# A change to a kernel

A Trainium2 kernel in Tile for eight cores. Each change is traced through the code before it is run; then its result is given, and at the end why.

## The inputs

From the reference program:

~~~python
kernel_name = 'mk_seq_preln_d1_jaxref_r4_4055ed'
~~~

The reference program's inputs, by name, type and shape, before any split over the cores:

~~~text
L0_attn_x: bfloat16 [2, 1024, 512]
L0_attn_Wq: bfloat16 [512, 512]
L0_attn_bq: bfloat16 [512]
L0_attn_Wk: bfloat16 [512, 512]
L0_attn_bk: bfloat16 [512]
L0_attn_Wv: bfloat16 [512, 512]
L0_attn_bv: bfloat16 [512]
L0_attn_Wo: bfloat16 [512, 512]
L0_attn_bo: bfloat16 [512]
L0_ffn_gate_w: bfloat16 [1408, 512]
L0_ffn_up_w: bfloat16 [1408, 512]
L0_ffn_down_w: bfloat16 [512, 1408]
L0_ffn_gate_s: bfloat16 [1408]
L0_ffn_up_s: bfloat16 [1408]
L0_ffn_down_s: bfloat16 [512]
~~~

## The kernel

This version passes the check below. Lines that stand in the diff are not repeated here, as marked.

~~~python
# ... lines 1 to 19 stand in the diff
        "L0_attn_bk": (g4,),
        "L0_attn_Wv": (g4, None),
        "L0_attn_bv": (g4,),
        "L0_attn_Wo": (r8, None),
        "L0_ffn_gate_w": (r8, None),
        "L0_ffn_up_w": (r8, None),
        "L0_ffn_down_w": (r8, None),
        "L0_ffn_gate_s": (r8,),
        "L0_ffn_up_s": (r8,),
        "L0_ffn_down_s": (r8,),
    }
def _tables():
    half = 16
    inv = 1.0 / 10000.0 ** (np.arange(half, dtype=np.float32) / np.float32(half))
    t = np.arange(1024, dtype=np.float32)
    fr = t[None, :] * inv.astype(np.float32)[:, None]
    cos, sin = np.cos(fr), np.sin(fr)
    c = np.zeros((128, 1024), np.float32)
    s = np.zeros((128, 1024), np.float32)
    for p in range(128):
# ... lines 40 to 50 stand in the diff
    x = ins["L0_attn_x"]
    cs_np, cst_np = _tables()
    cs_d = nc.inline_tensor(cs_np, name="rope_tables")
    cst_d = nc.inline_tensor(cst_np, name="perm_tables")
    with (
        tc.sbuf_pool(name="w", bufs=1) as wp,
        tc.sbuf_pool(name="work", bufs=2) as kp,
# ... lines 58 to 349 stand in the diff
~~~

## The check

Each version is built for the chip and then run in the instruction-level simulator with its race detector on. The run must end, and the outputs must be finite and agree with the reference within bounds. A version can fail by a data race, a semaphore race, a deadlock, NaN or inf, wrong values, a read of memory that it has not written, or a refusal by the build. The simulator fills memory that was never written with NaN and refuses most reads of bytes that still belong to an earlier tile. Tile gives a tile its slot at its first write; tiles of one tag take their slots in the order in which the code first writes them, while other ready work may be reordered; a deadlock over slots is found when the kernel is built.

## Change 1, to the kernel above

~~~diff
--- before.py
+++ after.py
@@ -1,19 +1,22 @@
 import numpy as np
 import ml_dtypes
 from concourse import mybir, bass
+from concourse.libnrt import PhysicalAddress, get_dma_mask_from_physical, logical_to_physical_core_id
+from concourse.kernels.custom_comms.operand import DstId, remote_transfer
 AF = mybir.ActivationFunctionType
 ALU = mybir.AluOpType
-AX = mybir.AxisListType
 BF = mybir.dt.bfloat16
 F32 = mybir.dt.float32
 I32 = mybir.dt.int32
+POOL = mybir.EngineType.Pool
 R8 = [list(range(8))]
 SCALE = 1.0 / float(np.sqrt(32.0))
 EPS = 1e-5
 def input_shard_spec():
-    g4 = ("core_a", "core_b")
+    g4 = ("core_b", "hbm")
     r8 = ("core_a", "core_b", "hbm")
     return {
+        "L0_attn_x": ("core_a", g4, None),
         "L0_attn_Wq": (g4, None),
         "L0_attn_bq": (g4,),
         "L0_attn_Wk": (g4, None),
@@ -40,11 +43,36 @@
         i = (p % 32) // 2
         c[p] = cos[i]
         s[p] = -sin[i] if p % 2 == 0 else sin[i]
-    cs = np.stack([c[:, :512], s[:, :512], c[:, 512:], s[:, 512:]], 1)
+    par = lambda a, k: a.reshape(128, 4, 2, 128)[:, :, k, :].reshape(128, 512)
+    cs = np.stack([par(c, 0), par(s, 0), par(c, 1), par(s, 1)], 1)
     ident = np.eye(128, dtype=np.float32)
     swap = ident[np.arange(128) ^ 1]
-    cst = np.stack([ident, swap], 1)
+    mask = np.where(np.arange(128)[:, None] > np.arange(128)[None, :], -1e30, 0.0)
+    cst = np.stack([ident, swap, mask], 1)
     return cs.astype(ml_dtypes.bfloat16), cst.astype(ml_dtypes.bfloat16)
+def _phys(arm, rank):
+    logical = arm.logical - arm.logical % 8 + rank
+    return logical_to_physical_core_id(logical, arm.node_id_4 & 1, trn_type="TRN2")
+def _p2p(cc, arm, ranks, dsts, srcs, sem, per):
+    transfers, taken = [], 0
+    for rank, dst, src in zip(ranks, dsts, srcs):
+        to = _phys(arm, rank)
+        free = get_dma_mask_from_physical(arm.pa.phys, to) & ~taken
+        mine = [e for e in range(16) if free >> e & 1][:per]
+        assert len(mine) == per
+        mask = sum(1 << e for e in mine)
+        taken |= mask
+        pa = PhysicalAddress.from_phys(to)
+        transfers.append(
+            remote_transfer(
+                dst_ids=[DstId(rid=pa.rid, pnc=pa.pnc)], dma_engine_mask=mask, remote_sem=sem.sem, src=src, dst=dst
+            )
+        )
+    cc.remote_dma_fused(transfers)
+PACKS = [
+    [[(0, 0)], [(0, 1), (0, 3)], [(0, 2), (1, 1)], [(1, 0), (1, 2)]],
+    [[(1, 0)], [(1, 1), (1, 3)], [(1, 2), (0, 2)], [(0, 0)], [(0, 1), (0, 3)]],
+]
 def kernel(tc, ins, outs):
     nc = tc.nc
     out = outs[0]
@@ -58,292 +86,276 @@
         tc.psum_pool(name="psS", bufs=2) as psS,
         tc.psum_pool(name="psB", bufs=4) as psB,
     ):
-        cst = wp.tile([128, 2, 128], BF, name="cst")
-        nc.scalar.dma_start(out=cst[:], in_=cst_d[:])
-        ident = cst[:, 0, :]
-        swap = cst[:, 1, :]
-        pid = nc.sync.partition_id()
-        xb0 = nc.sync.snap((pid % 2) * 1024)
-        xf = x[:, :, :].rearrange("b s h -> (b s) h")
-        xt = [wp.tile([128, 2, 512], BF, name=f"xt{i}") for i in range(4)]
-        for i in range(4):
-            nc.sync.dma_start(
-                out=xt[i][:],
-                in_=xf[bass.ds(xb0 + i * 256, 256), :].rearrange("(a p) h -> p a h", p=128),
-            )
+        xa = [wp.tile([128, 4, 4, 128], BF, name=f"xa{c}") for c in range(2)]
+        wo_e = wp.tile([128, 8, 4, 64], BF, name="wo_e")
+        g_e = wp.tile([128, 4, 8, 176], BF, name="g_e")
+        u_e = wp.tile([128, 4, 8, 176], BF, name="u_e")
+        d_e = wp.tile([128, 8, 11, 64], BF, name="d_e")
+        recv = [wp.tile([128, 4, 128], BF, name=f"recv{c}") for c in range(2)]
+        ye = [[wp.tile([128, 8, 256], BF, name=f"ye{c}{k}") for k in range(2)] for c in range(2)]
+        xt = wp.tile([128, 2, 512], BF, name="xt")
+        cst = wp.tile([128, 3, 128], BF, name="cst")
         wqkv = wp.tile([128, 3, 512], BF, name="wqkv")
-        for i, n in enumerate(["Wk", "Wq", "Wv"]):
-            nc.scalar.dma_start(out=wqkv[:, i, :], in_=ins["L0_attn_" + n][:, :])
         cs = [wp.tile([128, 2, 512], BF, name=f"cs{i}") for i in range(2)]
-        nc.scalar.dma_start(out=cs[0][:], in_=cs_d[:, 0:2, :])
-        bcol = wp.tile([128, 2], BF, name="bcol")
-        nc.gpsimd.dma_start(out=bcol[:, 0:1], in_=ins["L0_attn_bk"][:].unsqueeze(1))
-        nc.gpsimd.dma_start(out=bcol[:, 1:2], in_=ins["L0_attn_bq"][:].unsqueeze(1))
-        bvr = wp.tile([128, 128], BF, name="bvr")
-        nc.gpsimd.dma_start(out=bvr[:], in_=ins["L0_attn_bv"][:].unsqueeze(0).partition_broadcast(128) if False else ins["L0_attn_bv"][:].partition_broadcast(128))
-        nc.scalar.dma_start(out=cs[1][:], in_=cs_d[:, 2:4, :])
         gsh = wp.tile([88, 2, 512], BF, name="gsh")
         ush = wp.tile([88, 2, 512], BF, name="ush")
         dsh = wp.tile([64, 1408], BF, name="dsh")
         osh = wp.tile([64, 512], BF, name="osh")
-        gus = wp.tile([88, 2, 2], BF, name="gus")
-        dss = wp.tile([64, 1], BF, name="dss")
-        nc.scalar.dma_start(out=osh[:], in_=ins["L0_attn_Wo"][:, :])
-        nc.scalar.dma_start(out=gsh[:], in_=ins["L0_ffn_gate_w"][:, :].rearrange("(a p) h -> p a h", p=88))
-        nc.scalar.dma_start(out=ush[:], in_=ins["L0_ffn_up_w"][:, :].rearrange("(a p) h -> p a h", p=88))
-        nc.scalar.dma_start(out=dsh[:], in_=ins["L0_ffn_down_w"][:, :])
-        nc.gpsimd.dma_start(out=gus[:, 0, :], in_=ins["L0_ffn_gate_s"][:].rearrange("(a p) -> p a", p=88))
-        nc.gpsimd.dma_start(out=gus[:, 1, :], in_=ins["L0_ffn_up_s"][:].rearrange("(a p) -> p a", p=88))
-        nc.gpsimd.dma_start(out=dss[:], in_=ins["L0_ffn_down_s"][:].unsqueeze(1))
-        bor = wp.tile([128, 512], BF, name="bor")
-        nc.gpsimd.dma_start(out=bor[:], in_=ins["L0_attn_bo"][:].partition_broadcast(128))
-        xs0 = nc.sync.snap(pid * 64)
-        xs = []
+        rows = wp.tile([1, 1536], BF, name="rows")
         for c in range(2):
-            t = wp.tile([128, 512], BF, name=f"xs{c}")
-            for b in range(2):
-                nc.sync.dma_start(
-                    out=t[b * 64:(b + 1) * 64, :],
-                    in_=xf[bass.ds(xs0 + (b * 1024 + c * 512), 64), :],
-                )
-            xs.append(t)
-        def rstd_of(var, n, name):
-            ve = kp.tile([128, n], F32, name="ve", tag=name + "ve")
-            nh = kp.tile([128, n], F32, name="nh", tag=name + "nh")
-            yi = kp.tile([128, n], I32, name="yi", tag=name + "yi")
-            y = kp.tile([128, n], F32, name="y", tag=name + "y")
-            t = kp.tile([128, n], F32, name="t", tag=name + "t")
+            nc.sync.dma_start(out=xt[:, c, :], in_=x[0, c * 128:(c + 1) * 128, :])
+        nc.scalar.dma_start(out=cst[:], in_=cst_d[:])
+        for i, n in enumerate(["Wk", "Wq", "Wv"]):
+            (nc.scalar if i < 2 else nc.sync).dma_start(out=wqkv[:, i, :], in_=ins["L0_attn_" + n][:, :])
+        row_at = {}
+        at = 0
+        for n, w in (("attn_bk", 128), ("attn_bq", 128), ("attn_bv", 128), ("ffn_gate_s", 176), ("ffn_up_s", 176), ("ffn_down_s", 64), ("attn_bo", 512)):
+            row_at[n] = rows[0:1, at:at + w]
+            nc.gpsimd.dma_start(out=rows[0:1, at:at + w], in_=ins["L0_" + n][:].unsqueeze(0))
+            at += w
+        nc.sync.dma_start(out=osh[:], in_=ins["L0_attn_Wo"][:, :])
+        nc.sync.dma_start(out=gsh[:], in_=ins["L0_ffn_gate_w"][:, :].rearrange("(a p) h -> p a h", p=88))
+        nc.sync.dma_start(out=cs[0][:], in_=cs_d[:, 0:2, :])
+        nc.sync.dma_start(out=ush[:], in_=ins["L0_ffn_up_w"][:, :].rearrange("(a p) h -> p a h", p=88))
+        nc.sync.dma_start(out=cs[1][:], in_=cs_d[:, 2:4, :])
+        nc.sync.dma_start(out=dsh[:], in_=ins["L0_ffn_down_w"][:, :])
+        ident, swap, mask = cst[:, 0, :], cst[:, 1, :], cst[:, 2, :]
+        ones = wp.tile([1, 128], BF, name="ones")
+        nc.vector.memset(ones[:], 1.0)
+        def rstd_of(var, name):
+            ve = kp.tile([128, 1], F32, name="ve", tag=name + "ve")
+            nh = kp.tile([128, 1], F32, name="nh", tag=name + "nh")
+            yi = kp.tile([128, 1], I32, name="yi", tag=name + "yi")
+            y = kp.tile([128, 1], F32, name="y", tag=name + "y")
+            t = kp.tile([128, 1], F32, name="t", tag=name + "t")
             nc.vector.tensor_scalar(out=ve[:], in0=var, scalar1=EPS, scalar2=None, op0=ALU.add)
             nc.vector.tensor_scalar(out=nh[:], in0=var, scalar1=EPS, scalar2=-0.5, op0=ALU.add, op1=ALU.mult)
             nc.vector.tensor_scalar(out=yi[:], in0=ve[:].bitcast(I32), scalar1=1, scalar2=None, op0=ALU.logical_shift_right)
             nc.vector.tensor_scalar(out=y[:].bitcast(I32), in0=yi[:], scalar1=-1.0, scalar2=float(0x5F3759DF), op0=ALU.mult, op1=ALU.add)
             for _ in range(3):
-                nc.vector.tensor_tensor(out=t[:], in0=y[:], in1=y[:], op=ALU.mult)
-                nc.vector.tensor_tensor(out=t[:], in0=t[:], in1=nh[:], op=ALU.mult)
+                nc.vector.scalar_tensor_tensor(out=t[:], in0=y[:], scalar=nh[:, 0:1], in1=y[:], op0=ALU.mult, op1=ALU.mult)
                 nc.vector.scalar_tensor_tensor(out=y[:], in0=t[:], scalar=1.5, in1=y[:], op0=ALU.add, op1=ALU.mult)
             return y
-        wT = wp.tile([128, 5, 4, 128], BF, name="wT")
-        for i, (src, perm) in enumerate([(0, ident), (0, swap), (1, ident), (1, swap), (2, ident)]):
-            ps = psB.tile([128, 4, 128], BF, name="pst", tag="b")
-            for kb in range(4):
-                nc.tensor.transpose(ps[:, kb, :], wqkv[:, src, kb * 128:(kb + 1) * 128], perm)
-            nc.scalar.copy(wT[:, i, :, :], ps[:])
-        bps = psB.tile([128, 2], F32, name="bps", tag="b")
-        nc.tensor.matmul(bps[:], swap, bcol[:], start=True, stop=True)
-        brot = wp.tile([128, 4], F32, name="brot")
-        nc.vector.tensor_copy(brot[:, 1:4:2], bps[:])
-        nc.vector.tensor_copy(brot[:, 0:4:2], bcol[:])
-        xnT = wp.tile([128, 4, 1024], BF, name="xnT")
-        KT = wp.tile([128, 1024], BF, name="KT")
-        QT = wp.tile([128, 1024], BF, name="QT")
-        V = wp.tile([128, 8, 4, 33], BF, name="V")
-        nc.gpsimd.memset(V[:, :, :, 32:33], 1.0)
-        def head_half(c):
-            mv = kp.tile([128, 4, 2], F32, name="mv")
-            for t4 in range(4):
-                st = kp.tile([128, 6], F32, name="st", bufs=4)
-                xv = xt[2 * c + t4 // 2][:, t4 % 2, :]
-                nc.vector.bn_stats(st[:], xv)
-                nc.vector.bn_aggr(mv[:, t4, :], st[:])
-            rs = rstd_of(mv[:, :, 1], 4, "ln1")
-            nmr = kp.tile([128, 4], F32, name="nmr")
-            nc.vector.scalar_tensor_tensor(out=nmr[:], in0=mv[:, :, 0], scalar=-1.0, in1=rs[:], op0=ALU.mult, op1=ALU.mult)
-            for t4 in range(4):
-                xv = xt[2 * c + t4 // 2][:, t4 % 2, :]
-                xn = kp.tile([128, 512], BF, name="xn", bufs=4)
-                if t4 % 2 == 0:
-                    nc.scalar.activation(xn[:], xv, AF.Identity, bias=nmr[:, t4:t4 + 1], scale=rs[:, t4:t4 + 1])
-                else:
-                    nc.vector.tensor_scalar(out=xn[:], in0=xv, scalar1=mv[:, t4, 0:1], scalar2=rs[:, t4:t4 + 1], op0=ALU.subtract, op1=ALU.mult)
+        with tc.collective(
+            replica_groups=R8,
+            shared_outs=[xa[0][:], xa[1][:], wo_e[:], g_e[:], u_e[:], d_e[:], recv[0][:], recv[1][:]]
+            + [ye[c][k][:] for c in range(2) for k in range(2)],
+            sems=12,
+        ) as cc:
+            sem = cc.sems
+            def each_core():
+                for arm in tc.SwitchCoreId([POOL], n=128):
+                    r = arm.logical % 8
+                    yield arm, r, 4 * (r // 4), r % 4
+            xT = [wp.tile([128, 4, 128], BF, name=f"xT{c}") for c in range(2)]
+            def ln1(c):
+                st = kp.tile([128, 6], F32, name="st")
+                mv = kp.tile([128, 2], F32, name="mv")
+                nc.vector.bn_stats(st[:], xt[:, c, :])
+                nc.vector.bn_aggr(mv[:], st[:])
+                rs = rstd_of(mv[:, 1:2], "ln1")
+                xn = kp.tile([128, 512], BF, name="xn")
+                nc.vector.tensor_scalar(out=xn[:], in0=xt[:, c, :], scalar1=mv[:, 0:1], scalar2=rs[:, 0:1], op0=ALU.subtract, op1=ALU.mult)
                 ps = psB.tile([128, 4, 128], BF, name="pst", tag="b")
                 for kb in range(4):
                     nc.tensor.transpose(ps[:, kb, :], xn[:, kb * 128:(kb + 1) * 128], ident)
-                tok = (4 * c + t4) * 128
-                if t4 % 2 == 0:
-                    nc.scalar.copy(xnT[:, :, tok:tok + 128], ps[:])
-                else:
-                    nc.vector.tensor_copy(xnT[:, :, tok:tok + 128], ps[:])
-            sl = slice(512 * c, 512 * c + 512)
-            for dst, w0 in ((KT, 0), (QT, 2)):
-                pa = psB.tile([128, 512], F32, name="pa", tag="b")
+                nc.vector.tensor_copy(xT[c][:], ps[:])
+                for arm, r, b4, g in each_core():
+                    _p2p(cc, arm, [b4 + i for i in range(4)], [xa[c][:, g, :, :]] * 4, [xT[c][:]] * 4, sem[c], 4)
+                cc.wait_inc(sem[c], 16, acquire=[xa[c][:]])
+            ln1(0)
+            ln1(1)
+            wT = wp.tile([128, 5, 4, 128], BF, name="wT")
+            for i, (src, perm) in enumerate([(0, ident), (0, swap), (1, ident), (1, swap), (2, ident)]):
+                ps = psB.tile([128, 4, 128], BF, name="pst", tag="b")
                 for kb in range(4):
-                    nc.tensor.matmul(pa[:], wT[:, w0, kb, :], xnT[:, kb, sl], start=(kb == 0), stop=(kb == 3))
-                pr = psB.tile([128, 512], F32, name="pr", tag="b")
+                    nc.tensor.transpose(ps[:, kb, :], wqkv[:, src, kb * 128:(kb + 1) * 128], perm)
+                nc.scalar.copy(wT[:, i, :, :], ps[:])
+            bps = psB.tile([128, 2], F32, name="bps", tag="b")
+            for i, n in enumerate(("attn_bk", "attn_bq")):
+                nc.tensor.matmul(bps[:, i:i + 1], row_at[n], ones[:, 0:1], start=True, stop=True)
+            bcol = wp.tile([128, 2], BF, name="bcol")
+            brot = wp.tile([128, 4], F32, name="brot")
+            nc.scalar.copy(bcol[:], bps[:])
+            nc.scalar.copy(brot[:, 0:4:2], bps[:])
+            bps2 = psB.tile([128, 2], F32, name="bps2", tag="b")
+            nc.tensor.matmul(bps2[:], swap, bcol[:], start=True, stop=True)
+            nc.scalar.copy(brot[:, 1:4:2], bps2[:])
+            wo_m = wp.tile([128, 256], BF, name="wo_m")
+            g_m = wp.tile([128, 4, 176], BF, name="g_m")
+            u_m = wp.tile([128, 4, 176], BF, name="u_m")
+            d_m = wp.tile([128, 704], BF, name="d_m")
+            ps = psB.tile([128, 4, 64], BF, name="pst", tag="b")
+            for kb in range(4):
+                nc.tensor.transpose(ps[:, kb, :], osh[:, kb * 128:(kb + 1) * 128], ident[0:64, 0:64])
+            nc.scalar.copy(wo_m[:], ps[:].rearrange("p a b -> p (a b)"))
+            pc = psB.tile([128, 8], F32, name="pc", tag="b")
+            for k, n in enumerate(("ffn_gate_s", "ffn_up_s")):
+                for a in range(2):
+                    nc.tensor.matmul(pc[0:88, 2 * k + a:2 * k + a + 1], row_at[n][:, a * 88:a * 88 + 88], ones[:, 0:1], start=True, stop=True)
+            nc.tensor.matmul(pc[0:64, 4:5], row_at["ffn_down_s"], ones[:, 0:1], start=True, stop=True)
+            sc = wp.tile([128, 8], F32, name="sc")
+            nc.scalar.copy(sc[0:88, 0:4], pc[0:88, 0:4])
+            nc.scalar.copy(sc[0:64, 4:5], pc[0:64, 4:5])
+            dg = wp.tile([88, 5, 88], BF, name="dg")
+            for k in range(4):
+                nc.gpsimd.tensor_scalar(out=dg[:, k, :], in0=ident[0:88, 0:88], scalar1=sc[0:88, k:k + 1], scalar2=None, op0=ALU.mult)
+            nc.gpsimd.tensor_scalar(out=dg[0:64, 4, 0:64], in0=ident[0:64, 0:64], scalar1=sc[0:64, 4:5], scalar2=None, op0=ALU.mult)
+            for k, (sh, mm) in enumerate(((gsh, g_m), (ush, u_m))):
+                ps = psS.tile([128, 2, 512], F32, name="S", tag="s")
                 for kb in range(4):
-                    nc.tensor.matmul(pr[:], wT[:, w0 + 1, kb, :], xnT[:, kb, sl], start=(kb == 0), stop=(kb == 3))
-                ta = kp.tile([128, 512], BF, name="ta")
-                tb = kp.tile([128, 512], BF, name="tb")
-                nc.vector.scalar_tensor_tensor(out=ta[:], in0=pa[:], scalar=brot[:, w0:w0 + 1], in1=cs[c][:, 0, :], op0=ALU.add, op1=ALU.mult)
-                nc.vector.scalar_tensor_tensor(out=tb[:], in0=pr[:], scalar=brot[:, w0 + 1:w0 + 2], in1=cs[c][:, 1, :], op0=ALU.add, op1=ALU.mult)
-                nc.vector.tensor_tensor(out=dst[:, sl], in0=ta[:], in1=tb[:], op=ALU.add)
-            for j2 in range(2):
-                pv = psB.tile([128, 2, 128], F32, name="pv", tag="b")
-                for a in range(2):
-                    j = 4 * c + 2 * j2 + a
+                    for a in range(2):
+                        o = (kb % 2) * 176 + a * 88
+                        nc.tensor.matmul(ps[:, kb // 2, o:o + 88], sh[:, a, kb * 128:(kb + 1) * 128], dg[:, 2 * k + a, :], start=True, stop=True)
+                nc.scalar.copy(mm[:].rearrange("p (b k) c -> p b (k c)", b=2), ps[:, :, 0:352])
+            ps = psS.tile([128, 2, 512], F32, name="S", tag="s")
+            for ib in range(11):
+                nc.tensor.matmul(ps[:, ib // 8, (ib % 8) * 64:(ib % 8) * 64 + 64], dsh[:, ib * 128:(ib + 1) * 128], dg[0:64, 4, 0:64], start=True, stop=True)
+            nc.scalar.copy(d_m[:], ps[:].rearrange("p a b -> p (a b)")[:, 0:704])
+            n0 = cc.remote_dma_broadcast_einops(wo_e[:].rearrange("p r a b -> p r (a b)"), wo_m[:], remote_sem=sem[2], repeat="R p f -> S p R f")
+            n1 = cc.remote_dma_broadcast_einops(g_e[:], g_m[:], remote_sem=sem[3], repeat="R p k c -> S p k R c")
+            n2 = cc.remote_dma_broadcast_einops(u_e[:], u_m[:], remote_sem=sem[4], repeat="R p k c -> S p k R c")
+            n3 = cc.remote_dma_broadcast_einops(d_e[:].rearrange("p r a b -> p r (a b)"), d_m[:], remote_sem=sem[5], repeat="R p f -> S p R f")
+            cc.wait_inc(sem[2], n0, acquire=[wo_e[:]])
+            cc.wait_inc(sem[3], n1, acquire=[g_e[:]])
+            cc.wait_inc(sem[4], n2, acquire=[u_e[:]])
+            cc.wait_inc(sem[5], n3, acquire=[d_e[:]])
+            KT = [wp.tile([128, 4, 128], BF, name=f"KT{c}") for c in range(2)]
+            QT = [wp.tile([128, 4, 128], BF, name=f"QT{c}") for c in range(2)]
+            V = [wp.tile([128, 4, 4, 33], BF, name=f"V{c}") for c in range(2)]
+            for c in range(2):
+                nc.gpsimd.memset(V[c][:, :, :, 32:33], 1.0)
+            def qkv(c):
+                for dst, w0 in ((KT[c], 0), (QT[c], 2)):
+                    pa = psB.tile([128, 512], F32, name="pa", tag="b")
                     for kb in range(4):
-                        nc.tensor.matmul(pv[:, a, :], xnT[:, kb, j * 128:(j + 1) * 128], wT[:, 4, kb, :], start=(kb == 0), stop=(kb == 3))
-                j0 = 4 * c + 2 * j2
-                nc.vector.tensor_tensor(
-                    out=V[:, j0:j0 + 2, :, 0:32],
-                    in0=pv[:].rearrange("p a (h d) -> p a h d", h=4),
-                    in1=bvr[:].rearrange("p (h d) -> p h d", h=4).unsqueeze(1).broadcast_to([128, 2, 4, 32]),
-                    op=ALU.add,
-                )
-        def attention(c, sendT):
-            O = [psB.tile([128, 2, 4, 33], F32, name="O", tag="b") for _ in range(2)]
-            js = list(range(4 * c, 4 * c + 4)) + list(range(0, 4 * c))
-            last = {qb: [j for j in js if j <= qb][-1] for qb in range(4 * c, 4 * c + 4)}
-            for j in js:
-                q0 = max(j * 128, c * 512)
-                n = (c + 1) * 512 - q0
-                diag = j >= 4 * c
+                        nc.tensor.matmul(pa[:], wT[:, w0, kb, :], xa[c][:, :, kb, :], start=(kb == 0), stop=(kb == 3))
+                    pr = psB.tile([128, 512], F32, name="pr", tag="b")
+                    for kb in range(4):
+                        nc.tensor.matmul(pr[:], wT[:, w0 + 1, kb, :], xa[c][:, :, kb, :], start=(kb == 0), stop=(kb == 3))
+                    ta = kp.tile([128, 512], BF, name="ta")
+                    tb = kp.tile([128, 512], BF, name="tb")
+                    nc.vector.scalar_tensor_tensor(out=ta[:], in0=pa[:], scalar=brot[:, w0:w0 + 1], in1=cs[c][:, 0, :], op0=ALU.add, op1=ALU.mult)
+                    nc.vector.scalar_tensor_tensor(out=tb[:], in0=pr[:], scalar=brot[:, w0 + 1:w0 + 2], in1=cs[c][:, 1, :], op0=ALU.add, op1=ALU.mult)
+                    nc.vector.tensor_tensor(out=dst[:].rearrange("p i t -> p (i t)"), in0=ta[:], in1=tb[:], op=ALU.add)
+                pv = psB.tile([128, 4, 128], F32, name="pv", tag="b")
+                for i in range(4):
+                    for kb in range(4):
+                        nc.tensor.matmul(pv[:, i, :], xa[c][:, i, kb, :], wT[:, 4, kb, :], start=(kb == 0), stop=False)
+                    nc.tensor.matmul(pv[:, i, :], ones[:, 0:128], row_at["attn_bv"], start=False, stop=True)
+                nc.vector.tensor_copy(V[c][:, :, :, 0:32], pv[:].rearrange("p i (h d) -> p i h d", h=4))
+            send = [wp.tile([128, 4, 128], BF, name=f"send{c}") for c in range(2)]
+            def attention_pack(c, O, k):
+                jobs, at = [], 0
+                for pk, ik in PACKS[c][k]:
+                    i0 = ik + (1 if pk > c else 0)
+                    jobs.append((pk, ik, i0, at))
+                    at += (4 - i0) * 128
+                assert at == 512
                 for hp in range(2):
                     S = psS.tile([128, 2, 512], F32, name="S", tag="s")
                     for hh in range(2):
                         h = 2 * hp + hh
-                        nc.tensor.matmul(
-                            S[:, hh, 0:n],
-                            KT[32 * h:32 * h + 32, j * 128:(j + 1) * 128],
-                            QT[32 * h:32 * h + 32, q0:q0 + n],
-                            start=True, stop=True,
+                        first = True
+                        for pk, ik, i0, at in jobs:
+                            if pk == c:
+                                nc.tensor.matmul(S[:, hh, at:at + 128], ident, mask, start=first, stop=False, skip_group_check=True)
+                                first = False
+                        for n, (pk, ik, i0, at) in enumerate(jobs):
+                            nc.tensor.matmul(
+                                S[:, hh, at:at + (4 - i0) * 128],
+                                KT[pk][32 * h:32 * h + 32, ik, :],
+                                QT[c][32 * h:32 * h + 32, i0:4, :],
+                                start=first, stop=(n == len(jobs) - 1), skip_group_check=True,
+                            )
+                            first = False
+                    P = kp.tile([128, 2, 512], BF, name="P", bufs=6)
+                    nc.scalar.activation(P[:], S[:], AF.Exp, scale=SCALE)
+                    for n, (pk, ik, i0, at) in enumerate(jobs):
+                        for i in range(i0, 4):
+                            for hh in range(2):
+                                h = 2 * hp + hh
+                                q = at + (i - i0) * 128
+                                nc.tensor.matmul(
+                                    O[i // 2][:, i % 2, h, :], P[:, hh, q:q + 128], V[pk][:, ik, h, :],
+                                    start=(k == 0 and n == 0 and h == 0 and i % 2 == 0), stop=False,
+                                    skip_group_check=True,
+                                )
+            def attention_out(c, O):
+                for o2 in range(2):
+                    ri = kp.tile([128, 2, 4], F32, name="ri")
+                    nc.vector.reciprocal(ri[:], O[o2][:, :, :, 32])
+                    at = kp.tile([128, 2, 4, 32], BF, name="at")
+                    nc.vector.tensor_tensor(
+                        out=at[:], in0=O[o2][:, :, :, 0:32],
+                        in1=ri[:].unsqueeze(3).broadcast_to([128, 2, 4, 32]), op=ALU.mult,
+                    )
+                    pt = psB.tile([128, 2, 128], BF, name="pt", tag="b")
+                    for a in range(2):
+                        nc.tensor.transpose(pt[:, a, :], at[:, a, :, :].rearrange("p h d -> p (h d)"), ident)
+                    nc.vector.tensor_copy(send[c][:, 2 * o2:2 * o2 + 2, :], pt[:])
+                for arm, r, b4, g in each_core():
+                    _p2p(cc, arm, [b4 + i for i in range(4)], [recv[c][:, g, :]] * 4, [send[c][:, i, :] for i in range(4)], sem[6 + c], 4)
+                cc.wait_inc(sem[6 + c], 16, acquire=[recv[c][:]])
+            def ffn(c):
+                py = psB.tile([128, 512], F32, name="py", tag="b")
+                nc.tensor.matmul(py[:], ident, xt[:, c, :], start=True, stop=False)
+                nc.tensor.matmul(py[:], ones[:, 0:128], row_at["attn_bo"], start=False, stop=False)
+                for g in range(4):
+                    nc.tensor.matmul(py[:], recv[c][:, g, :], wo_e[:, :, g, :], start=False, stop=(g == 3))
+                x2 = kp.tile([128, 512], F32, name="x2")
+                nc.scalar.copy(x2[:], py[:])
+                st = kp.tile([128, 6], F32, name="st2")
+                mv = kp.tile([128, 2], F32, name="mv2")
+                nc.vector.bn_stats(st[:], py[:])
+                nc.vector.bn_aggr(mv[:], st[:])
+                rs = rstd_of(mv[:, 1:2], "ln2")
+                xn = kp.tile([128, 512], BF, name="xn2")
+                nc.vector.tensor_scalar(out=xn[:], in0=x2[:], scalar1=mv[:, 0:1], scalar2=rs[:, 0:1], op0=ALU.subtract, op1=ALU.mult)
+                ps = psB.tile([128, 4, 128], BF, name="pst", tag="b")
+                for kb in range(4):
+                    nc.tensor.transpose(ps[:, kb, :], xn[:, kb * 128:(kb + 1) * 128], ident)
+                x2T = kp.tile([128, 4, 128], BF, name="xT2")
+                nc.vector.tensor_copy(x2T[:], ps[:])
+                hT = kp.tile([128, 11, 128], BF, name="hT")
+                for j0 in range(0, 11, 2):
+                    nj = min(2, 11 - j0)
+                    pg = psB.tile([128, 2, 2, 128], F32, name="pg", tag="b")
+                    for m, we in enumerate((g_e, u_e)):
+                        for a in range(nj):
+                            for kb in range(4):
+                                wv = we[:, kb, :, :].rearrange("p r c -> p (r c)")
+                                nc.tensor.matmul(pg[:, m, a, :], wv[:, (j0 + a) * 128:(j0 + a + 1) * 128], x2T[:, kb, :], start=(kb == 0), stop=(kb == 3))
+                    th = kp.tile([128, 2, 128], F32, name="th")
+                    nc.scalar.activation(th[:, 0:nj, :], pg[:, 0, 0:nj, :], AF.Tanh, scale=0.5)
+                    sg = kp.tile([128, 2, 128], F32, name="sg")
+                    nc.vector.scalar_tensor_tensor(out=sg[:, 0:nj, :], in0=th[:, 0:nj, :], scalar=1.0, in1=pg[:, 0, 0:nj, :], op0=ALU.add, op1=ALU.mult)
+                    nc.vector.scalar_tensor_tensor(out=hT[:, j0:j0 + nj, :], in0=pg[:, 1, 0:nj, :], scalar=0.5, in1=sg[:, 0:nj, :], op0=ALU.mult, op1=ALU.mult)
+                for k in range(2):
+                    pd = psB.tile([128, 256], F32, name="pd", tag="b")
+                    for ib in range(11):
+                        nc.tensor.matmul(pd[:], hT[:, ib, :], d_e[:, 4 * k:4 * k + 4, ib, :], start=(ib == 0), stop=(ib == 10))
+                    yo = kp.tile([128, 256], BF, name="yo", bufs=4)
+                    nc.vector.tensor_tensor(out=yo[:], in0=pd[:], in1=x2[:, 256 * k:256 * k + 256], op=ALU.add)
+                    s = sem[8 + 2 * c + k]
+                    for arm, r, b4, g in each_core():
+                        _p2p(cc, arm, [0], [ye[c][k][:, r, :]], [yo[:]], s, 8)
+                        if r == 0:
+                            cc.wait_inc(s, 64, acquire=[ye[c][k][:]])
+                    for b in range(2):
+                        (nc.sync if b == 0 else nc.scalar).dma_start(
+                            out=out[b, :, 256 * k:256 * k + 256].rearrange("(g c p) h -> c p g h", g=4, c=2)[c],
+                            in_=ye[c][k][:, 4 * b:4 * b + 4, :],
                         )
-                    P = kp.tile([128, 2, 512], BF, name="P", bufs=6)
-                    nc.scalar.activation(P[:, :, 0:n], S[:, :, 0:n], AF.Exp, scale=SCALE)
-                    if diag:
-                        nc.gpsimd.affine_select(
-                            out=P[:, :, 0:128], in_=P[:, :, 0:128], pattern=[[0, 2], [1, 128]],
-                            compare_op=ALU.is_ge, fill=0.0, base=0, channel_multiplier=-1,
-                        )
-                    for qb in range(q0 // 128, 4 * (c + 1)):
-                        ql = qb - 4 * c
-                        for hh in range(2):
-                            h = 2 * hp + hh
-                            nc.tensor.matmul(
-                                O[ql // 2][:, ql % 2, h, :],
-                                P[:, hh, qb * 128 - q0:qb * 128 - q0 + 128],
-                                V[:, j, h, :],
-                                start=(j == js[0] and h == 0 and ql % 2 == 0), stop=(j == last[qb] and h == 3 and ql % 2 == 1),
-                                skip_group_check=True,
-                            )
-            for o2 in range(2):
-                ri = kp.tile([128, 2, 4], F32, name="ri")
-                nc.vector.reciprocal(ri[:], O[o2][:, :, :, 32])
-                at = kp.tile([128, 2, 4, 32], BF, name="at")
-                nc.vector.tensor_tensor(
-                    out=at[:], in0=O[o2][:, :, :, 0:32],
-                    in1=ri[:].unsqueeze(3).broadcast_to([128, 2, 4, 32]), op=ALU.mult,
-                )
-                pt = psB.tile([128, 2, 128], BF, name="pt", tag="b")
-                for a in range(2):
-                    nc.tensor.transpose(pt[:, a, :], at[:, a, :, :].rearrange("p h d -> p (h d)"), ident)
-                nc.vector.tensor_copy(sendT[:, o2 * 4:o2 * 4 + 4, :].rearrange("p s t -> p (s t)"), pt[:].rearrange("p a t -> p (a t)"))
-        wo_m = wp.tile([128, 256], BF, name="wo_m")
-        g_m = wp.tile([128, 4, 176], BF, name="g_m")
-        u_m = wp.tile([128, 4, 176], BF, name="u_m")
-        d_m = wp.tile([128, 704], BF, name="d_m")
-        wo_e = wp.tile([128, 8, 4, 64], BF, name="wo_e")
-        g_e = wp.tile([128, 4, 8, 176], BF, name="g_e")
-        u_e = wp.tile([128, 4, 8, 176], BF, name="u_e")
-        d_e = wp.tile([128, 8, 11, 64], BF, name="d_e")
-        send = [wp.tile([128, 8, 64], BF, name=f"send{c}") for c in range(2)]
-        recv = [wp.tile([128, 8, 64], BF, name=f"recv{c}") for c in range(2)]
-        yo = [wp.tile([128, 512], BF, name=f"yo{c}") for c in range(2)]
-        ye = [wp.tile([128, 8, 512], BF, name=f"ye{c}") for c in range(2)]
-        def weight_shards():
-            gs32 = kp.tile([88, 2, 2], F32, name="gs32")
-            ds32 = kp.tile([64, 1], F32, name="ds32")
-            nc.vector.tensor_copy(gs32[:], gus[:])
-            nc.vector.tensor_copy(ds32[:], dss[:])
-            ps = psB.tile([128, 4, 64], BF, name="pst", tag="b")
-            for kb in range(4):
-                nc.tensor.transpose(ps[:, kb, :], osh[:, kb * 128:(kb + 1) * 128], ident[0:64, 0:64])
-            nc.vector.tensor_copy(wo_m[:], ps[:].rearrange("p a b -> p (a b)"))
-            for k, (sh, mm) in enumerate(((gsh, g_m), (ush, u_m))):
-                sc = kp.tile([88, 2, 512], BF, name="sc")
-                for a in range(2):
-                    nc.vector.tensor_scalar(out=sc[:, a, :], in0=sh[:, a, :], scalar1=gs32[:, k, a:a + 1], scalar2=None, op0=ALU.mult)
-                ps = psB.tile([128, 4, 176], BF, name="psw", tag="b")
-                for kb in range(4):
-                    for a in range(2):
-                        nc.tensor.transpose(ps[:, kb, a * 88:a * 88 + 88], sc[:, a, kb * 128:(kb + 1) * 128], ident[0:88, 0:88])
-                nc.vector.tensor_copy(mm[:], ps[:])
-            dc = kp.tile([64, 1408], BF, name="dc")
-            nc.vector.tensor_scalar(out=dc[:], in0=dsh[:], scalar1=ds32[:, 0:1], scalar2=None, op0=ALU.mult)
-            ps = psB.tile([128, 11, 64], BF, name="psd", tag="b")
-            for ib in range(11):
-                nc.tensor.transpose(ps[:, ib, :], dc[:, ib * 128:(ib + 1) * 128], ident[0:64, 0:64])
-            nc.vector.tensor_copy(d_m[:], ps[:].rearrange("p a b -> p (a b)"))
-        def weight_gather():
-            with tc.collective(replica_groups=R8, shared_outs=[wo_e[:], g_e[:], u_e[:], d_e[:]], sems=4) as cc:
-                s = cc.sems
-                n0 = cc.remote_dma_broadcast_einops(wo_e[:].rearrange("p r a b -> p r (a b)"), wo_m[:], remote_sem=s[0], repeat="R p f -> S p R f")
-                n1 = cc.remote_dma_broadcast_einops(g_e[:], g_m[:], remote_sem=s[1], repeat="R p k c -> S p k R c")
-                n2 = cc.remote_dma_broadcast_einops(u_e[:], u_m[:], remote_sem=s[2], repeat="R p k c -> S p k R c")
-                n3 = cc.remote_dma_broadcast_einops(d_e[:].rearrange("p r a b -> p r (a b)"), d_m[:], remote_sem=s[3], repeat="R p f -> S p R f")
-                cc.wait_inc(s[0], n0, acquire=[wo_e[:]])
-                cc.wait_inc(s[1], n1, acquire=[g_e[:]])
-                cc.wait_inc(s[2], n2, acquire=[u_e[:]])
-                cc.wait_inc(s[3], n3, acquire=[d_e[:]])
-        def a2a(c):
-            with tc.collective(replica_groups=R8, shared_outs=[recv[c][:]], sems=1) as cc:
-                n = cc.remote_dma_broadcast_einops(recv[c][:], send[c][:], remote_sem=cc.sems[0], rearrange="R p S f -> S p R f")
-                cc.wait_inc(cc.sems[0], n, acquire=[recv[c][:]])
-        def ffn(c):
-            xb = kp.tile([128, 512], F32, name="xb")
-            nc.gpsimd.tensor_tensor(out=xb[:], in0=xs[c][:], in1=bor[:], op=ALU.add)
-            py = psB.tile([128, 512], F32, name="py", tag="b")
-            for g in range(4):
-                nc.tensor.matmul(py[:], recv[c][:, 2 * g:2 * g + 2, :].rearrange("p r t -> p (r t)"), wo_e[:, :, g, :], start=(g == 0), stop=(g == 3))
-            x2 = kp.tile([128, 512], F32, name="x2")
-            nc.vector.tensor_tensor(out=x2[:], in0=py[:], in1=xb[:], op=ALU.add)
-            st = kp.tile([128, 6], F32, name="st2")
-            mv = kp.tile([128, 2], F32, name="mv2")
-            nc.vector.bn_stats(st[:], x2[:])
-            nc.vector.bn_aggr(mv[:], st[:])
-            rs = rstd_of(mv[:, 1:2], 1, "ln2")
-            xn = kp.tile([128, 512], BF, name="xn2")
-            nc.vector.tensor_scalar(out=xn[:], in0=x2[:], scalar1=mv[:, 0:1], scalar2=rs[:, 0:1], op0=ALU.subtract, op1=ALU.mult)
-            ps = psB.tile([128, 4, 128], BF, name="pst", tag="b")
-            for kb in range(4):
-                nc.tensor.transpose(ps[:, kb, :], xn[:, kb * 128:(kb + 1) * 128], ident)
-            xT = kp.tile([128, 4, 128], BF, name="xT2")
-            nc.vector.tensor_copy(xT[:], ps[:])
-            hT = kp.tile([128, 11, 128], BF, name="hT")
-            for j0 in range(0, 11, 2):
-                nj = min(2, 11 - j0)
-                pg = psB.tile([128, 2, 2, 128], F32, name="pg", tag="b")
-                for m, we in enumerate((g_e, u_e)):
-                    for a in range(nj):
-                        for kb in range(4):
-                            wv = we[:, kb, :, :].rearrange("p r c -> p (r c)")
-                            nc.tensor.matmul(pg[:, m, a, :], wv[:, (j0 + a) * 128:(j0 + a + 1) * 128], xT[:, kb, :], start=(kb == 0), stop=(kb == 3))
-                th = kp.tile([128, 2, 128], F32, name="th")
-                nc.scalar.activation(th[:, 0:nj, :], pg[:, 0, 0:nj, :], AF.Tanh, scale=0.5)
-                sg = kp.tile([128, 2, 128], F32, name="sg")
-                nc.vector.scalar_tensor_tensor(out=sg[:, 0:nj, :], in0=th[:, 0:nj, :], scalar=1.0, in1=pg[:, 0, 0:nj, :], op0=ALU.add, op1=ALU.mult)
-                nc.vector.scalar_tensor_tensor(out=hT[:, j0:j0 + nj, :], in0=pg[:, 1, 0:nj, :], scalar=0.5, in1=sg[:, 0:nj, :], op0=ALU.mult, op1=ALU.mult)
-            pd = psB.tile([128, 512], F32, name="pd", tag="b")
-            for ib in range(11):
-                nc.tensor.matmul(pd[:], hT[:, ib, :], d_e[:, :, ib, :], start=(ib == 0), stop=(ib == 10))
-            nc.vector.tensor_tensor(out=yo[c][:], in0=pd[:], in1=x2[:], op=ALU.add)
-        def gather(c):
-            with tc.collective(replica_groups=R8, shared_outs=[ye[c][:]], sems=1) as cc:
-                n = cc.remote_dma_broadcast_einops(ye[c][:], yo[c][:], remote_sem=cc.sems[0], repeat="R p f -> S p R f")
-                cc.wait_inc(cc.sems[0], n, acquire=[ye[c][:]])
-            for b in range(2):
-                (nc.sync if b == 0 else nc.scalar).dma_start(
-                    out=out[b, c * 512:(c + 1) * 512, :].rearrange("(r t) h -> t r h", r=8),
-                    in_=ye[c][b * 64:(b + 1) * 64, :, :],
-                )
-        head_half(0)
-        attention(0, send[0])
-        weight_shards()
-        head_half(1)
-        weight_gather()
-        a2a(0)
-        attention(1, send[1])
-        ffn(0)
-        a2a(1)
-        gather(0)
-        ffn(1)
-        gather(1)
+            qkv(0)
+            qkv(1)
+            O = [psB.tile([128, 2, 4, 33], F32, name="O", tag="b") for _ in range(2)]
+            for k in range(4):
+                attention_pack(0, O, k)
+            attention_out(0, O)
+            O = [psB.tile([128, 2, 4, 33], F32, name="O", tag="b") for _ in range(2)]
+            for k in range(5):
+                attention_pack(1, O, k)
+            attention_out(1, O)
+            ffn(0)
+            ffn(1)
~~~

### Trace

1. Hunks in order.
 - Imports, `g4` becomes ("core_b","hbm"), and x is sharded ("core_a", g4, None).
 - `_tables` reorders columns by parity and adds a mask. `_phys`, `_p2p` and `PACKS` are new.
 - Loads: x is now a local `xt` [128,2,512]; biases and scales go into `rows` [1,1536].
 - One collective with 12 semaphores and twelve shared tiles replaces five collectives.
 - `ln1`, weight prep, `qkv`, `attention_pack`, `attention_out` and `ffn` are rewritten. psB tag "b" has 4 one-bank slots and psS tag "s" has 2 two-bank slots.
 - Output: `ye[c][k]` is sent to rank 0 only, then `out` is stored by all cores.

2. Sharding. `b4 = 4 * (r // 4)` and `g = r % 4`. With core_a as the major axis, ranks 0-3 hold batch 0 and 4-7 hold batch 1, with g = (core_b, hbm). The old code used `pid % 2` as batch with (core_a, core_b) as head group, so the bits are ordered core_a, core_b, hbm. Each core gets x of [1,256,512], and `x[0, c*128:...]` covers it. Chunk c of rank g holds tokens 256g+128c onward. The tables' `reshape(128, 4, 2, 128)[:, :, k, :]` picks the same tokens in order (i, t), as does `xa[c][:, :, kb, :]`.

3. Semaphore counts. `_p2p(..., sem[c], 4)` sends four transfers on four disjoint engines each (`taken`). Every receiver has 4 senders × 4 engines = 16, which `wait_inc(sem[c], 16)` matches. sem[6+c] is alike. For the result, 8 senders × 8 engines = 64, matching `wait_inc(s, 64`. Indices are 0,1 for x, 2-5 for weights, 6,7 for attention and 8+2c+k up to 11: twelve distinct, one wait each. Each wait takes the full count, so no early increment can stand in for another sender.

4. Could the waits deadlock? Order on every core is x0, x1, weights, attention 0, attention 1, then four result sends. No send depends on a wait that comes later in that list. Rank 0 waits on sem 8 while the others send; the others do not wait for rank 0's result. No cycle appears in the printed lines. How `SwitchCoreId` is built is not printed.

5. Packs, c=0. (0,0): i0=0, 512 columns. (0,1)+(0,3): 384+128. (0,2)+(1,1): 256 + (i0=2) 256. (1,0)+(1,2): 384+128. (1,3) would have i0=4 and is empty. For c=1: (1,0) 512; (1,1)+(1,3) 384+128; (1,2)+(0,2) 256+256; (0,0) 512; (0,1)+(0,3) 384+128. The assert holds for all nine. Key block 2·ik+pk against query block 2·i+c gives i≥ik, or ik+1 when pk>c. Only pk==c is diagonal, and only those get the mask on their first 128 columns.

6. Does the mask survive in S? First trip: `ident`, `mask` with start=True clears the bank of hh and writes 128 columns; QK without start adds there and overwrites 128..511, whose bits are clear. Pack (0,1)+(0,3): masks go at 0 (start) and at 384 (no start, overwrite), then QK adds on both. Pack (0,0) for c=1 has no mask, so `first` is still True at the QK matmul; in the last pack (0,3) has no start and overwrites columns 384-511 with clear bits. This is the Trainium skill's PSUM rule: first_mm clears a whole bank's bits, then each column overwrites once and adds later. The mask is −1e30 where p>f, key above query; Exp gives 0, finite.

7. Row tiles in one bank. The skill's PSUM page warns of different row tiles writing one bank. Bank hh of one S gets the full-height mask and a single K=32 tile h = 2hp+hh. The page's measured case is different row tiles of one tiling mode; here the full-height matmul and the K=32 tile are not of one tiling mode. The next h goes to another S slot, or waits for Exp. No conflict is established.

8. O accumulation. The start condition is k==0, n==0, h==0, i even: i=0 clears O[0], i=2 clears O[1]. Pack 0 holds all i with one job, so i=1 and h=1..3 overwrite clear columns at k=0, and later packs add. `stop=False` throughout: is a stop needed before the reciprocal? last_mm has no effect on the chip by the PSUM page, and a synchronised mid-group read is allowed; `skip_group_check=True` is set. Closes on the chip's rule.

9. PSUM slots. Two O tiles plus two pt tiles make four. The second O pair is first written after both pt; by then the first O pair is read through `ri` and `at`, so slots free. qkv uses pa, pr, pv in turn. psS 4 banks + psB 4 banks = 8.

10. K=1 matmuls. `row_at[n]` is [1,128] and `ones[:, 0:1]` [1,1], giving a [128,1] column. The second start in bps clears bits only, keeping column 0's data. `brot[:, 0:4:2]` gets plain and 1:4:2 gets swapped biases, matching w0 = 0 and 2. The V bias is added by ones × row, inside pv's group.

11. Scales as a diagonal. `sh.T @ dg` gives [128,88]; offsets 0, 88, 176, 264 fill 352 columns of each bank, and the copy reads exactly `0:352`. d: 8 blocks fill bank 0, 3 give 192 more, total 704, all read columns written. `sc` rows 0:88 and 0:64 are written before Pool reads them from SBUF; no Pool operand is in PSUM.

12. ffn. py = xt + bo + Σ recv[g]·wo_e[g], one group, stop at g==3. ACT copies py while DVE reads it; Tile orders two engines on one bank. `rstd_of`: (y·nh)·y, then (t+1.5)·y, the same Newton step as before. pd takes columns 256k through `4 * k:4 * k + 4`, four ranks of 64. yo has 4 buffers for 4 uses, so no send source is overwritten.

13. Output. `ye[c][k][:, 4b:4b+4, :]` goes to tokens 256g+128c+p of batch b, correct on rank 0 behind its wait. On ranks 1-7 nothing writes ye: `_p2p(cc, arm, [0], ...)` names rank 0 only, while both `dma_start` lines run on every core. There `out` receives unwritten bytes, NaN in the simulator. Does that fail? Previously all ranks held the full result. The printed lines do not say whether outputs of ranks 1-7 are compared, or whether a plain DMA of NaN bytes is refused. The `r == 0` wait is consistent with a result taken from rank 0, but does not prove it.

14. Weighing. Arithmetic, masks, banks, counts and layouts close. The riskiest access is the store from ye on ranks 1-7; on rank 0 it is closed by `cc.wait_inc(s, 64, acquire=[ye[c][k][:]])`. If other ranks count, the failure would be unwritten bytes or NaN. The forecast leans to a pass, with that one clear reservation.

Verdict before the run: it passes the check (chance of passing: 66 in 100).

### Result

The version read memory that it had not written, or went out of bounds.

~~~text
concourse.bass_interp.WorkerFailure: Worker process crashed during simulation: 2 (exit code 1), 3 (exit code 1), 4 (exit code 1), 5 (exit code 1), 6 (exit code 1), 8 (exit code 1)
Worker 2 raised RuntimeError: Attempt to read data for sbuf tensor ye00_114 (id: 14) accessed memory that's uninitialized
(The other workers' errors are in this exception's `raised`, and on stderr.)
~~~

## Trying a fix

Step 13 found this fault. The message's `ye00_114` is `ye[0][0]`: `_p2p(cc, arm, [0], ...)` fills it on rank 0 only, while every core stores it. A repair must fill every rank's `ye`; guarding the stores would leave the other ranks' `out` unwritten.

~~~diff
--- before.py
+++ after.py
@@ -339,8 +339,6 @@
                     nc.vector.tensor_tensor(out=yo[:], in0=pd[:], in1=x2[:, 256 * k:256 * k + 256], op=ALU.add)
                     s = sem[8 + 2 * c + k]
-                    for arm, r, b4, g in each_core():
-                        _p2p(cc, arm, [0], [ye[c][k][:, r, :]], [yo[:]], s, 8)
-                        if r == 0:
-                            cc.wait_inc(s, 64, acquire=[ye[c][k][:]])
+                    ny = cc.remote_dma_broadcast_einops(ye[c][k][:], yo[:], remote_sem=s, repeat="R p f -> S p R f")
+                    cc.wait_inc(s, ny, acquire=[ye[c][k][:]])
                     for b in range(2):
                         (nc.sync if b == 0 else nc.scalar).dma_start(
~~~

Each of the eight senders pushes `yo` into its own rank slot of all four `ye` tiles on every core, and both stores follow the acquire of the returned count. The form matches the weight gathers in the same collective, and the tiles stay as they are. The risk is a second fault in the point-to-point sends or the numerics, since the crash ended the run before the outputs were compared. Chance of passing: 82 in 100.

The patched version passed the check.

The run confirms that the unwritten read is gone; the patched version was not run on a chip. It cures the fault: all eight cores receive every slot before storing. It gives up the gather to rank 0 only and its engine split. "A repair must fill every rank's `ye`" is not established: stores kept to rank 0's arm are another place to mend, untried, and whether the check needs the other ranks' `out` is not printed.

## Why change 1 failed

The deciding rule is the check's own: a plain DMA whose source is an SBUF tile never written fails. Before the change, `gather(c)` broadcast `yo[c]` into every core's `ye[c]`, and each core's stores waited for that count.

On a chip the same stores would copy stale SBUF bytes into `out` on ranks 1-7; rank 0's result is unaffected. Whether that is harm depends on who uses the other copies.

The trace in hindsight. Step 13 found the lines and went wrong on the consequence. It asked whether "a plain DMA of NaN bytes is refused" and left that open. The check section had already listed "a read of memory that it has not written" as a failure in itself, whatever the outputs hold, so whether ranks 1-7 are compared could not save this version. Step 14 then leaned to a pass although rank 0's wait closes the access on one core of eight only.

Step 4 gave the waits as an order that every core goes through and had rank 0 wait on sem 8. `wait_inc` by default executes nothing; later uses of the acquired buffers wait, so the order it lists is not one the waits impose. For the x, weight and attention transfers its finding of no deadlock stands, since the patched version keeps them and passed. The result sends were replaced, so the pass does not test them, nor step 3's count of 64.

Step 7 ended on "No conflict is established" and settled no rule. It also said that the next h goes to another S slot, but within one `hp` the second h (`hh` = 1) writes the other bank of the same S. The failing run stopped on the read of `ye`; the patched version has the same matmuls, so the check reported no conflict there, which does not settle what the chip does.

To carry over. When a broadcast to all cores is narrowed to one receiver, check that every later read of the receive buffer is narrowed too, or finds its bytes written in another way; under this check a store from a never-written tile fails by itself, whether or not that core's output is compared.
